# A change to a kernel

A Trainium2 kernel in raw Bass. Each change is traced through the code before it is run; then its result is given, and at the end why.

## The inputs

From the reference program:

~~~python
kernel_name = 'mk_flamingo_gated_d4_seqx_r8_96be85'
~~~

The reference program's inputs, by name, type and shape:

~~~text
x: float32 [4, 256, 256]
ctx_1024: float32 [4, 256, 128]
g_xattn: float32 [4]
g_ffn: float32 [4]
L0_xattn_Wq: float32 [128, 128]
L0_xattn_bq: float32 [128]
L0_xattn_Wk: float32 [128, 128]
L0_xattn_bk: float32 [128]
L0_ffn_gate_w: float32 [64, 256]
L0_ffn_w_gate: float32 [64, 256, 128]
L0_ffn_w_up: float32 [64, 256, 128]
L0_ffn_w_down: float32 [64, 128, 256]
L1_xattn_in_proj_w: float32 [256, 128]
L1_xattn_conv_w: float32 [256, 4]
L1_xattn_conv_b: float32 [256]
L1_xattn_x_proj_w: float32 [40, 256]
L1_xattn_dt_proj_w: float32 [256, 8]
L1_xattn_dt_proj_b: float32 [256]
L1_xattn_A_log: float32 [256, 16]
L1_xattn_D: float32 [256]
L1_ffn_A: float32 [64, 16, 256]
L1_ffn_B: float32 [64, 256, 16]
L1_ffn_W: float32 [256, 256]
L1_ffn_bias: float32 [256]
L2_xattn_Wq: float32 [256, 2048]
L2_xattn_Wk: float32 [128, 2048]
L2_xattn_Wv: float32 [128, 2048]
L2_xattn_Wo: float32 [2048, 256]
L2_xattn_gq: float32 [128]
L2_xattn_gk: float32 [128]
L2_ffn_Wr: float32 [8, 256]
L2_ffn_Wg: float32 [8, 176, 256]
L2_ffn_Wu: float32 [8, 176, 256]
L2_ffn_Wd: float32 [8, 256, 176]
L2_ffn_Wsg: float32 [352, 256]
L2_ffn_Wsu: float32 [352, 256]
L2_ffn_Wsd: float32 [256, 352]
L3_xattn_in_proj_w: float32 [256, 128]
L3_xattn_conv_w: float32 [256, 1, 4]
L3_xattn_conv_b: float32 [256]
L3_xattn_x_proj_w: float32 [40, 256]
L3_xattn_dt_proj_w: float32 [256, 8]
L3_xattn_dt_proj_b: float32 [256]
L3_xattn_A_log: float32 [256, 16]
L3_xattn_D: float32 [256]
L3_ffn_gate_w: float32 [32, 256]
L3_ffn_Wg: float32 [32, 256, 96]
L3_ffn_Wu: float32 [32, 256, 96]
L3_ffn_Wd: float32 [32, 96, 256]
L3_ffn_cWg: float32 [16, 256, 128]
L3_ffn_cWu: float32 [16, 256, 128]
L3_ffn_cWd: float32 [16, 128, 256]
~~~

## The kernel

This version passes the check below. Parts that the changes do not touch are left out, as marked.

~~~python
from contextlib import ExitStack
import concourse.bass as bass
from concourse import mybir
F32 = mybir.dt.float32
BF16 = mybir.dt.bfloat16
I32 = mybir.dt.int32
U32 = mybir.dt.uint32
ALU = mybir.AluOpType
ACT = mybir.ActivationFunctionType
AX_X = mybir.AxisListType.X
ds = bass.ds
P = 128
B, S, D = 4, 256, 256
C = 128
T = B * S
NT = T // P
HD = D // P
TPB = S // P
HALF = 512
# ... lines 20 to 41 left out
def flamingo_kernel(nc, A, out):
    with ExitStack() as ctx:
# ... lines 44 to 48 left out
        bank = [ctx.enter_context(nc.psum_tensor(f"bank{i}", [P, HALF], F32)) for i in range(8)]
# ... lines 50 to 53 left out
        ident = sb("ident", [P, P])
        stats = sb("stats", [P, NT, 6])
        moments = sb("moments", [P, NT, 2])
        var_eps = sb("var_eps", [P, NT])
        rstd = sb("rstd", [P, NT])
        minus_half = sb("minus_half", [P, NT])
        gates = sb("gates", [P, 2, LAYERS])
        tanh_g = sb("tanh_g", [P, 2, LAYERS])
        arena = sb("arena", [P, ARENA])
        def area(at, *shape):
            n = 1
            for k in shape:
                n *= k
            assert at + n <= ARENA, (at, n)
            v = arena[:, at:at + n]
            if len(shape) == 2:
                v = v.rearrange("p (a b) -> p a b", a=shape[0])
            elif len(shape) == 3:
                v = v.rearrange("p (a b c) -> p a b c", a=shape[0], b=shape[1])
            return v
        s_dve = sem("s_dve")
        s_act = sem("s_act")
        s_pool = sem("s_pool")
        ctx_rows = y[:, :, 0:C]
        wqk_rows = sb("wqk_rows", [P, 2, C])
        gw_rows = sb("gw_rows", [64, D])
        wqkT = sb("wqkT", [P, 2, P])
        gwT = sb("gwT", [P, HD, 64])
        bqk = sb("bqk", [P, 2])
        s_ld_ctx = sem("s_ld_ctx")
        s_ld_w0 = sem("s_ld_w0")
        s_ld_x = sem("s_ld_x")
        s_ld_g = sem("s_ld_g")
        s_const = sem("s_const")
        s_prep_t = sem("s_prep_t")
        s_prep = sem("s_prep")
        s_gate = sem("s_gate")
        N_W0 = 5
        prep_groups = [
            ([ctx_rows[:, i, :] for i in range(4)], ctxT[:, 0:512]),
            ([ctx_rows[:, i, :] for i in range(4, 8)], ctxT[:, 512:1024]),
            ([wqk_rows[:, i, :] for i in range(2)], wqkT[:, :, :].rearrange("p a b -> p (a b)")),
            ([gw_rows[:, h * P:(h + 1) * P] for h in range(HD)], gwT[:, :, :].rearrange("p a b -> p (a b)")),
        ]
        def prep_sp(sp):
            sp.dma_start(ctx_rows, A["ctx_1024"].rearrange("b (h p) c -> p (b h) c", p=P)).then_inc(s_ld_ctx, 16)
            sp.dma_start(wqk_rows[:, 0, :], A["L0_xattn_Wq"]).then_inc(s_ld_w0, 16)
            sp.dma_start(wqk_rows[:, 1, :], A["L0_xattn_Wk"]).then_inc(s_ld_w0, 16)
# ... lines 102 to 109 stand in the diff
            link = pool_link
            link(nc.gpsimd.memset(ident[:, :], 0.0))
# ... lines 112 to 126 stand in the diff
                for src in blocks:
                    rows = src.shape[0]
# ... lines 129 to 138 stand in the diff
        s_rstd = sem("s_rstd")
        s_y = sem("s_y")
        s_yT_t = sem("s_yT_t")
        s_yT = sem("s_yT")
        norms = {"n": 0, "t": 0}
        def norm_dve(dve, k):
            for i in range(NT):
                last = nc.vector.bn_stats(stats[:, i, :], x[:, i, :])
            dve_link(last)
            for i in range(NT):
                last = nc.vector.bn_aggr(moments[:, i, :], stats[:, i, :])
            dve_link(last)
            nc.vector.tensor_scalar(var_eps[:, :], moments[:, :, 1], EPS, None, ALU.add).then_inc(s_var, 1)
            dve.wait_ge(s_rstd, k + 1)
            for i in range(NT):
                nc.vector.tensor_scalar(y[:, i, :], x[:, i, :], moments[:, i, 0:1], rstd[:, i:i + 1],
                                        ALU.subtract, ALU.mult).then_inc(s_y, 1)
        def norm_pool(pool, k):
            pool.wait_ge(s_var, k + 1)
            nc.gpsimd.tensor_tensor(rstd[:, :], var_eps[:, :], minus_half[:, :], ALU.pow).then_inc(s_rstd, 1)
        def norm_pe(pe, k, t):
            for j in range(NT // 2):
                pe.wait_ge(s_y, NT * k + 2 * j + 2)
                m = t * NT // 2 + j
                if m >= 2:
                    pe.wait_ge(s_yT, m - 1)
                for h in range(HD):
                    for i in range(2):
                        last = nc.tensor.transpose(bank[m % 2][:, (2 * h + i) * P:(2 * h + i + 1) * P],
                                                   y[:, 2 * j + i, h * P:(h + 1) * P], ident[:, :])
                last.then_inc(s_yT_t, 1)
        def norm_act(act, t):
            for j in range(NT // 2):
                m = t * NT // 2 + j
                act.wait_ge(s_yT_t, m + 1)
                nc.scalar.copy(yT[:, :, 2 * j * P:(2 * j + 2) * P],
                               bank[m % 2][:, :].rearrange("p (h n) -> p h n", h=HD)).then_inc(s_yT, 1)
        SSM = ("L1_xattn_", "L3_xattn_")
        DI, DS, DR, DC = 256, 16, 8, 4
        HC = DI // P
        NB = 4
        GB = DS // NB
        GROUPS = B * GB * HC
        PAD = 4 + S
        bc_rows = nc.dram_tensor("bc_rows", [2, B, 2 * DS, S], F32, kind="Internal").ap()
        ssm_y = sb("ssm_y", [P, 2, B, HC, S])
        at = SSM_AT
        ssm_delta = area(at, HC, T); at += HC * T
# ... lines 187 to 196 left out
        ssm_pad = area(at, HC * B, PAD); at += HC * B * PAD
        ssm_v = area(at, HC, T); at += HC * T
# ... lines 199 to 202 left out
        ssm_w = ssm_v
# ... lines 204 to 210 left out
        conv_w = sb("conv_w", [P, 2, HC, DC])
        ssm_par = sb("ssm_par", [P, 3, 2, HC])
# ... lines 213 to 216 left out
        s_sp_pad = sem("s_sp_pad")
        s_sp_v = sem("s_sp_v")
        s_sp_u = sem("s_sp_u")
        s_sp_dblp = sem("s_sp_dblp")
        s_sp_dbl = sem("s_sp_dbl")
        s_sp_bc = sem("s_sp_bc")
        s_sp_dtp = sem("s_sp_dtp")
        s_sp_e = sem("s_sp_e")
        s_sp_done = sem("s_sp_done")
        s_A = sem("s_A")
        s_ssm_B = [sem(f"s_ssm_B{r}") for r in range(2)]
        s_ssm_C = [sem(f"s_ssm_C{r}") for r in range(2)]
        s_ssm_decay = sem("s_ssm_decay")
        s_ssm_in = sem("s_ssm_in")
        s_ssm_go = sem("s_ssm_go")
        s_ssm_h = sem("s_ssm_h")
        s_ssm_hC = sem("s_ssm_hC")
        s_ssm_sum = sem("s_ssm_sum")
        s_ssm_y = sem("s_ssm_y")
        s_ssm_red = sem("s_ssm_red")
        s_ssm_red_y = sem("s_ssm_red_y")
        ssm_part = sb("ssm_part", [P, S])
        prep_groups += [
            ([win_rows[:, m, c, :] for m in range(2) for c in range(HC)], winT[:, :, :].rearrange("p a b -> p (a b)")),
            ([xp_rows[:, m, c * P:(c + 1) * P] for m in range(2) for c in range(HC)],
             xpT[:, :, :].rearrange("p a b -> p (a b)")),
            ([dt_rows[:, m, c, :] for m in range(2) for c in range(HC)], dtT[:, :, :].rearrange("p a b -> p (a b)")),
        ]
        def ssm_loads_sp(sp):
            for m, name in enumerate(SSM):
                loads = [
                    (win_rows[:, m, :, :], A[name + "in_proj_w"].rearrange("(c p) k -> p c k", p=P)),
                    (xp_rows[:, m, :], A[name + "x_proj_w"]),
                    (dt_rows[:, m, :, :], A[name + "dt_proj_w"].rearrange("(c p) r -> p c r", p=P)),
                    (conv_w[:, m, :, :], A[name + "conv_w"].rearrange("(c p) k -> p c k" if m == 0 else "(c p) a k -> p c (a k)", p=P)),
                    (ssm_par[:, 0, m, :], A[name + "conv_b"].rearrange("(c p) -> p c", p=P)),
                    (ssm_par[:, 1, m, :], A[name + "dt_proj_b"].rearrange("(c p) -> p c", p=P)),
                    (ssm_par[:, 2, m, :], A[name + "D"].rearrange("(c p) -> p c", p=P)),
                    (ssm_A[:, m, :, :], A[name + "A_log"].rearrange("(c p) n -> p c n", p=P)),
                ]
                for dst, src in loads:
                    sp.dma_start(dst, src).then_inc(s_ld_ssm, 16)
        def ssm_A_act(act):
            act.wait_ge(s_ld_ssm, 16 * 16)
            flat = ssm_A[:, :, :, :].rearrange("p m c n -> p (m c n)")
            act_link(nc.scalar.activation(flat, flat, ACT.Exp))
            nc.scalar.mul(flat, flat, -1.0).then_inc(s_A, 1)
        def ssm_bank(i):
            return bank[4 + i]
        def ssm_in_pe(pe, m):
            if m:
# ... lines 268 to 273 stand in the diff
                                     start=True, stop=True).then_inc(s_sp_xin, 1)
        def ssm_in_act(act, m):
            if m:
                act.wait_ge(s_ssm_sum, GROUPS)
                act.wait_ge(s_ssm_y, B * HC)
            for c in range(HC):
                for h in range(2):
# ... lines 281 to 286 stand in the diff
        def ssm_in_dve(dve, m):
            if m:
                dve.wait_ge(s_ssm_sum, GROUPS)
# ... lines 290 to 309 stand in the diff
                for c in range(HC):
                    last = nc.tensor.matmul(ssm_bank(h)[0:DR + 2 * DS, :], xpT[:, HC * m + c, :],
                                            ssm_u[:, c, h * HALF:(h + 1) * HALF], start=(c == 0), stop=(c == HC - 1))
                last.then_inc(s_sp_dblp, 1)
            pe.wait_ge(s_sp_dbl, 2 * m + 2)
            for c in range(HC):
                for h in range(2):
                    nc.tensor.matmul(ssm_bank(2 * c + h)[:, :], dtT[:, HC * m + c, :],
                                     x_dbl[0:DR, h * HALF:(h + 1) * HALF], start=True, stop=True).then_inc(s_sp_dtp, 1)
        def ssm_dt_act(act, m):
            for h in range(2):
                act.wait_ge(s_sp_dblp, 2 * m + h + 1)
                if m:
                    act.wait_ge(s_sp_bc, 16)
                nc.scalar.copy(x_dbl[:, h * HALF:(h + 1) * HALF], ssm_bank(h)[0:DR + 2 * DS, :]).then_inc(s_sp_dbl, 1)
            for c in range(HC):
                for h in range(2):
                    cols = slice(h * HALF, (h + 1) * HALF)
                    act.wait_ge(s_sp_dtp, 4 * m + 2 * c + h + 1)
                    bias = ssm_par[:, 1, m, c:c + 1]
                    nc.scalar.activation(ssm_lin[:, c, cols], ssm_bank(2 * c + h)[:, :], ACT.Relu, bias=bias)
                    act_link(nc.scalar.activation(ssm_e[:, c, cols], ssm_bank(2 * c + h)[:, :], ACT.Abs, bias=bias))
                    nc.scalar.activation(ssm_e[:, c, cols], ssm_e[:, c, cols], ACT.Exp, scale=-1.0).then_inc(s_sp_e, 1)
        def ssm_bc_sp(sp, m):
            sp.wait_ge(s_sp_dbl, 2 * m + 2)
            sp.dma_start(bc_rows[m].rearrange("b n l -> n b l"),
                         x_dbl[DR:, :].rearrange("n (b l) -> n b l", b=B)).then_inc(s_sp_bc, 16)
        def ssm_dt_dve(dve, m, c):
            V = nc.vector
            e, s, w, t, lin, u = (z[:, c, :] for z in (ssm_e, ssm_s, ssm_w, ssm_delta, ssm_lin, ssm_u))
            dve.wait_ge(s_sp_e, 4 * m + 2 * c + 2)
            dve_link(V.tensor_scalar(t, e, 2.0, None, ALU.add))
            dve_link(V.reciprocal(t, t))
            dve_link(V.tensor_tensor(s, e, t, ALU.mult))
            dve_link(V.tensor_tensor(w, s, s, ALU.mult))
            dve_link(V.tensor_scalar(t, w, 1.0 / 13.0, None, ALU.mult))
            for k in (11, 9, 7, 5, 3):
                dve_link(V.scalar_tensor_tensor(out=t, in0=t, scalar=1.0 / k, in1=w, op0=ALU.add, op1=ALU.mult))
            dve_link(V.scalar_tensor_tensor(out=t, in0=t, scalar=1.0, in1=s, op0=ALU.add, op1=ALU.mult))
            dve_link(V.scalar_tensor_tensor(out=t, in0=t, scalar=2.0, in1=lin, op0=ALU.mult, op1=ALU.add))
            V.tensor_tensor(s, t, u, ALU.mult)
            dve_link(V.tensor_scalar(ssm_y[:, m, :, c, :], u.rearrange("p (b l) -> p b l", b=B),
                                     ssm_par[:, 2, m, c:c + 1], None, ALU.mult))
            if c < HC - 1:
                return
            V.memset(ssm_decay.rearrange("p a (n l) -> p (a n) l", l=S)[:, :, 0:1], 0.0).then_inc(s_sp_done, 1)
        def ssm_load_sp(sp, m, b, g):
# ... lines 357 to 363 left out
            for k, (dst, sems) in enumerate(((ssm_B, s_ssm_B), (ssm_C, s_ssm_C))):
                src = bc_rows[m][ds(b, 1), k * DS + g * NB:k * DS + (g + 1) * NB, :].rearrange("a n l -> a (n l)")
                sp.dma_start(dst[:, g % 2, :], src.to_broadcast([P, NB * S])).then_inc(sems[g % 2], 16)
# ... lines 367 to 444 left out
        s_z_x = sem("s_z_x")
        def gated_act(act, m, k):
            for b in range(B):
                act.wait_ge(s_y, NT * k + TPB * (b + 1))
                nc.scalar.activation(z_gate[:, TPB * b:TPB * (b + 1), :], y[:, TPB * b:TPB * (b + 1), :],
                                     ACT.Silu).then_inc(s_z_silu, 1)
        def gated_dve(dve, m, k):
            norm_dve(dve, k)
            if m:
                dve.wait_ge(s_ssm_red_y, GROUPS)
            else:
                dve.wait_ge(s_ssm_y, B * HC)
            for b in range(B + 1):
                if b < B:
                    dve.wait_ge(s_z_silu, m * B + b + 1)
                    rows = z_gate[:, TPB * b:TPB * (b + 1), :]
                    nc.vector.tensor_tensor(rows, rows, ssm_y[:, m, b, :, :], ALU.mult).then_inc(s_z_prod, 1)
                if b:
                    dve.wait_ge(s_z_t, m * B + b)
                    rows = x[:, TPB * (b - 1):TPB * b, :].rearrange("p a n -> p (a n)")
                    nc.vector.scalar_tensor_tensor(out=rows, in0=bank[b % 2][:, :], scalar=tanh_g[:, 0, 2 * m + 1:2 * m + 2],
                                                   in1=rows, op0=ALU.mult, op1=ALU.add).then_inc(s_z_x, 1)
        def gated_pe(pe, m):
            for b in range(B):
                pe.wait_ge(s_z_prod, m * B + b + 1)
                if b >= 2:
                    pe.wait_ge(s_z_x, m * B + b - 1)
                for j in range(TPB):
                    for c in range(HC):
                        last = nc.tensor.transpose(bank[(b + 1) % 2][:, j * S + c * P:j * S + (c + 1) * P],
                                                   z_gate[:, TPB * b + c, j * P:(j + 1) * P], ident[:, :])
                last.then_inc(s_z_t, 1)
        att_q = area(0, T)
        att_k = area(T, T)
        att_e = area(2 * T, 2, TPB, S)
        att_T = area(2 * T + 2 * TPB * S, 2, TPB, S)
        att_top = sb("att_top", [P, 2, TPB])
        att_sum = sb("att_sum", [P, 2, TPB])
        att_inv = sb("att_inv", [P, 2, TPB])
        s_l0_qkp = sem("s_l0_qkp")
        s_l0_qk = sem("s_l0_qk")
        s_l0_energy = sem("s_l0_energy")
        s_l0_top = sem("s_l0_top")
        s_l0_exp = sem("s_l0_exp")
        s_l0_att = sem("s_l0_att")
        s_l0_attTp = sem("s_l0_attTp")
        s_l0_attT = sem("s_l0_attT")
# ... lines 492 to 516 stand in the diff
            if b >= 2:
                pe.wait_ge(s_l0_attT, b - 1)
            for j in range(TPB):
                for i in range(TPB):
                    last = nc.tensor.transpose(turned[:, j * S + i * P:j * S + (i + 1) * P],
                                               att_e[:, b % 2, i, j * P:(j + 1) * P], ident[:, :])
            last.then_inc(s_l0_attTp, 1)
            pe.wait_ge(s_l0_attT, b + 1)
            pe.wait_ge(s_yT, NT // 2)
            if b >= 2:
                pe.wait_ge(s_l0_x, b - 1)
            for i in range(TPB):
                for j in range(TPB):
                    last = nc.tensor.matmul(bank[b % 2][:, i * S:(i + 1) * S],
                                            yT[:, j, b * S + i * P:b * S + (i + 1) * P], att_T[:, b % 2, j, :],
                                            start=(j == 0), stop=(j == TPB - 1))
            last.then_inc(s_l0_out, 1)
        def l0x_act(act):
            for w in range(2):
                for h in range(2):
                    act.wait_ge(s_l0_qkp, 2 * w + h + 1)
                    dst = (att_q, att_k)[w][:, h * HALF:(h + 1) * HALF]
                    nc.scalar.activation(dst, bank[2 + 2 * w + h][:, :], ACT.Identity,
                                         bias=bqk[:, w:w + 1]).then_inc(s_l0_qk, 1)
            norm_act(act, 0)
            for b in range(B):
                act.wait_ge(s_l0_top, b + 1)
                if b >= 2:
                    act.wait_ge(s_l0_attTp, b - 1)
                for i in range(TPB):
# ... lines 547 to 555 stand in the diff
                act.wait_ge(s_l0_out, b - 1)
            nc.scalar.copy(att_T[:, b % 2, :, :].rearrange("p a b -> p (a b)"), bank[4 + b % 2][:, :]).then_inc(s_l0_attT, 1)
        def l0x_dve(dve):
# ... lines 559 to 564 stand in the diff
                    dve.wait_ge(s_l0_exp, TPB * (b - 1))
                nc.vector.tensor_reduce(att_top[:, b % 2, :], bank[2 + b % 2][:, :].rearrange("p (i n) -> p i n", i=TPB),
                                        AX_X, ALU.max, negate=True).then_inc(s_l0_top, 1)
                dve.wait_ge(s_l0_exp, TPB * (b + 1))
                dve_link(nc.vector.reciprocal(att_inv[:, b % 2, :], att_sum[:, b % 2, :]))
                for i in range(TPB):
# ... lines 571 to 576 stand in the diff
        def l0x_dve_add(dve, b):
            dve.wait_ge(s_l0_out, b + 1)
            if b == 0:
                dve.wait_ge(s_gate, 1)
            rows = x[:, TPB * b:TPB * (b + 1), :].rearrange("p a b -> p (a b)")
            nc.vector.scalar_tensor_tensor(out=rows, in0=bank[b % 2][:, :], scalar=tanh_g[:, 0, 0:1], in1=rows,
                                           op0=ALU.mult, op1=ALU.add).then_inc(s_l0_x, 1)
        E0, K0, CAP, F0 = 64, 8, 128, 128
        PAIRS = E0 // 2
        RING, TURN = 4, 8
        slot_token = nc.dram_tensor("slot_token", [CAP * E0, 1], I32, kind="Internal").ap()
        y_rows = nc.dram_tensor("y_rows", [T, D], F32, kind="Internal").ap()
        slot_out = nc.dram_tensor("slot_out", [CAP * E0, D], F32, kind="Internal").ap()
        at = 0
        f0_prob = area(at, NT, E0); at += NT * E0
        f0_left = area(at, NT, E0); at += NT * E0
        f0_eq = area(at, K0, E0); at += K0 * E0
        F0_W = at
        assert F0_W == F0_W_AT
        f0_wg = area(at, RING, 2, D); at += RING * 2 * D
        f0_wu = area(at, RING, 2, D); at += RING * 2 * D
        f0_wd = area(at, RING, 2, D); at += RING * 2 * D
        f0_xg = area(at, RING, 2, D); at += RING * 2 * D
        f0_xgT = area(at, RING, 2 * D); at += RING * 2 * D
        f0_sg = area(at, RING, 2 * P); at += RING * 2 * P
        f0_hT = area(at, RING, 2 * P); at += RING * 2 * P
        f0_act = area(at, 2 * P); at += 2 * P
        f0_ye = area(at, RING, 2 * D); at += RING * 2 * D
        F0_END = at
        GR = 3 * RING * 2
        f0_back = area(F0_W, GR, D)
        f0_mask = sb("f0_mask", [P, NT, E0], BF16)
        tri = sb("tri", [P, P], BF16)
        ones_b = sb("ones_b", [P, P], BF16)
        iota_e = sb("iota_e", [P, E0])
        token_id = sb("token_id", [P, NT], I32)
        zero_slots = sb("zero_slots", [P, E0], I32)
        slots = sb("slots", [P, E0], I32)
        f0_top = sb("f0_top", [P, NT])
        f0_sum = sb("f0_sum", [P, NT])
        f0_w = sb("f0_w", [P, NT, K0])
        f0_i = sb("f0_i", [P, NT, K0], U32)
        f0_if = sb("f0_if", [P, NT, K0])
        f0_pos = sb("f0_pos", [P, NT, K0])
        f0_ok = sb("f0_ok", [P, NT, K0])
        f0_loc = sb("f0_loc", [P, NT, K0])
        f0_put = sb("f0_put", [P, NT, K0], I32)
        f0_get = sb("f0_get", [P, NT, K0], I32)
# ... lines 625 to 658 left out
        def f0_weights_sp(sp):
            def load(n, r):
                for m, (dst, name) in enumerate(((f0_wg, "L0_ffn_w_gate"), (f0_wu, "L0_ffn_w_up"), (f0_wd, "L0_ffn_w_down"))):
# ... lines 662 to 665 left out
                    sp.dma_start(dst[:, r, :, :], src[:, ds(2 * n, 2), :]).then_inc(s_f0_w[r], 16)
# ... lines 667 to 703 left out
        def f0_pool(pool):
# ... lines 705 to 731 left out
            for m, (i, k) in enumerate(f0_order):
# ... lines 733 to 738 left out
        def f0_pe(pe):
            norm_pe(pe, 1, 1)
            pe.wait_ge(s_yT, NT)
# ... lines 742 to 762 left out
            def gate_up(n, r, m, tn):
# ... lines 764 to 767 left out
                for w, wt in enumerate((f0_wg, f0_wu)):
# ... lines 769 to 851 left out
        def f0_dve(dve):
# ... lines 853 to 873 left out
            for i in range(NT):
                dve_link(nc.vector.tensor_tensor(f0_eq, iota_e[:, :].unsqueeze(1).to_broadcast([P, K0, E0]),
                                                 f0_if[:, i, :].unsqueeze(2).to_broadcast([P, K0, E0]), ALU.is_equal))
                dve_link(nc.vector.tensor_tensor(
                    f0_eq, f0_eq, bank[3][:, i * E0:(i + 1) * E0].unsqueeze(1).to_broadcast([P, K0, E0]), ALU.mult))
                dve_link(nc.vector.tensor_reduce(f0_pos[:, i, :], f0_eq, AX_X, ALU.add))
            dve_link(nc.vector.tensor_scalar(f0_ok[:, :, :], f0_pos[:, :, :], float(CAP), None, ALU.is_lt))
            dve_link(nc.vector.tensor_tensor(f0_w[:, :, :], f0_w[:, :, :], f0_ok[:, :, :], ALU.mult))
            dve_link(nc.vector.tensor_scalar(f0_w[:, :, :], f0_w[:, :, :], tanh_g[:, 1, 0:1], None, ALU.mult))
            dve_link(nc.vector.tensor_scalar(f0_pos[:, :, :], f0_pos[:, :, :], float(CAP - 1), float(E0), ALU.min, ALU.mult))
            dve_link(nc.vector.tensor_tensor(f0_loc[:, :, :], f0_pos[:, :, :], f0_if[:, :, :], ALU.add))
            dve_link(nc.vector.tensor_copy(f0_get[:, :, :], f0_loc[:, :, :]))
            dve_link(nc.vector.tensor_scalar(f0_ok[:, :, :], f0_ok[:, :, :], -float(CAP * E0), float(CAP * E0),
                                             ALU.mult, ALU.add))
            nc.vector.tensor_tensor(f0_put[:, :, :], f0_loc[:, :, :], f0_ok[:, :, :], ALU.add).then_inc(s_f0_idx, 1)
            def mult(n, r, m):
                dve.wait_ge(s_f0_sg, n + 1)
                if not (isinstance(n, int) and n < RING):
                    dve.wait_ge(s_f0_d, n - (RING - 1))
                if not (isinstance(n, int) and n < 1):
                    dve.wait_ge(s_f0_h, n)
                nc.vector.scalar_tensor_tensor(out=f0_act, in0=f0_sg[:, r, :], scalar=1.0, in1=bank[2 + m][:, 0:2 * P],
                                               op0=ALU.add, op1=ALU.mult).then_inc(s_f0_act, 1)
                dve.wait_ge(s_f0_act, n + 1)
                nc.vector.scalar_tensor_tensor(out=f0_hT[:, r, :], in0=f0_act, scalar=0.5, in1=bank[2 + m][:, 2 * P:4 * P],
                                               op0=ALU.mult, op1=ALU.mult).then_inc(s_f0_h, 1)
            def evict(n, r, m, tn):
                dve.wait_ge(s_f0_d, n + 1)
                if not (isinstance(n, int) and n < RING):
                    dve.wait_ge(s_f0_st[r], tn * 16)
                nc.vector.tensor_copy(f0_ye[:, r, :], bank[4 + m][:, :]).then_inc(s_f0_ye, 1)
            for c in range(HC):
                ssm_dt_dve(dve, 0, c)
            for j in range(GB * HC):
                ssm_dve(dve, 0, 0, j)
            for n in range(TURN):
                mult(n, n % RING, n % 2)
                if n:
                    evict(n - 1, (n - 1) % RING, (n - 1) % 2, (n - 1) // RING)
            with dve.Fori(1, PAIRS // TURN) as i:
                for k in range(TURN):
                    mult(i * TURN + k, k % RING, k % 2)
                    evict(i * TURN + (k - 1), (k - 1) % RING, (k - 1) % 2, i * (TURN // RING) + (k - 1) // RING)
                    ssm_dve(dve, 0, i, k, pool=True)
            n = PAIRS - 1
            evict(n, n % RING, n % 2, n // RING)
            ssm_sum_dve(dve, 0, B - 1)
# ... lines 921 to 929 stand in the diff
                    dve.wait_ge(s_f0_back[m % GR // GB_ROWS], 16 * fetched)
                if m >= 2:
                    dve.wait_ge(s_f0_x, m - 1)
                nc.vector.scalar_tensor_tensor(out=x[:, i, :], in0=f0_back[:, m % GR, :], scalar=f0_w[:, i, k:k + 1],
                                               in1=x[:, i, :], op0=ALU.mult, op1=ALU.add).then_inc(s_f0_x, 1)
        A1, R1, K1 = 64, 16, 4
        AR = A1 * R1
        CH = AR // P
        l1_back_end = F0_W + GR * D
        l1_AT = area(l1_back_end, HD, AR)
        l1_BT = area(l1_back_end + 2048, CH, D)
        l1_raw = l1_back_end + 4096
        l1_Arows = area(l1_raw, CH, D)
        l1_Brows = area(l1_raw + 2048, HD, AR)
        l1_Wrows = area(0, HD, D)
        l1_WT = area(512, HD, D)
        l1_sq = area(l1_raw, AR)
        l1_mv = area(l1_raw + 1024, AR)
        l1_P = area(l1_raw + 2048, 2, AR)
        l1_free = F0_W + NT * S
        l1_PT = area(l1_free, 2, AR)
        l1_eq = area(l1_free + 2 * AR, K1 * A1)
        assert l1_free + 2 * AR + K1 * A1 <= l1_back_end
        l1_arrow = sb("l1_arrow", [P, A1])
        l1_top = sb("l1_top", [P, 8])
        l1_idx = sb("l1_idx", [P, 8], U32)
        l1_idxf = sb("l1_idxf", [P, 8])
        l1_mask = sb("l1_mask", [P, 2, A1])
        l1_v = sb("l1_v", [P, 2, R1])
        l1_bias = sb("l1_bias", [1, D])
        ones_row = sb("ones_row", [1, P])
        ones_col = sb("ones_col", [P, 1])
        s_l1_ld = sem("s_l1_ld")
        s_l1_pt = sem("s_l1_pt")
        s_l1_prep = sem("s_l1_prep")
        s_l1_vec = sem("s_l1_vec")
        s_l1_sq = sem("s_l1_sq")
        s_l1_mv = sem("s_l1_mv")
        s_l1_v = sem("s_l1_v")
        s_l1_P = sem("s_l1_P")
        s_l1_Pt = sem("s_l1_Pt")
        s_l1_PT = sem("s_l1_PT")
        s_l1_out = sem("s_l1_out")
        s_l1_x = sem("s_l1_x")
        s_ones = sem("s_ones")
        l1_groups = [([l1_Arows[:, 4 * q + i, h * P:(h + 1) * P] for i in range(4)], l1_AT[:, h, q * HALF:(q + 1) * HALF])
                     for h in range(HD) for q in range(2)]
# ... lines 977 to 991 left out
        def turn_pe(pe, groups, banks, written, copied, loads={}):
            for n, (blocks, dst) in enumerate(groups):
# ... lines 994 to 999 left out
                for src in blocks:
# ... lines 1001 to 1004 left out
        def turn_act(act, groups, banks, written, copied):
            for n, (blocks, dst) in enumerate(groups):
                act.wait_ge(written[0], written[1] + n + 1)
                nc.scalar.copy(dst, bank[banks[n % 2]][0:dst.shape[0], 0:dst.shape[1]]).then_inc(copied[0], 1)
# ... lines 1009 to 1013 left out
        def l1_pe(pe):
            norm_pe(pe, 3, 2)
            pe.wait_ge(s_yT, 3 * NT // 2)
# ... lines 1017 to 1027 left out
            for i in range(NT):
                if i + 1 < NT:
                    vectors(i + 1)
                dst = bank[i % 2][:, 0:D]
                if i >= 2:
                    pe.wait_ge(s_l1_x, i - 1)
                for h in range(HD):
                    nc.tensor.matmul(dst, yT[:, h, i * P:(i + 1) * P], l1_WT[:, h, :], start=(h == 0), stop=False)
                nc.tensor.matmul(dst, ones_row[0:1, :], l1_bias[0:1, :], start=False, stop=False)
# ... lines 1037 to 1044 left out
                for c in range(CH):
                    last = nc.tensor.matmul(dst, l1_PT[:, i % 2, c * P:(c + 1) * P], l1_BT[:, c, :],
# ... lines 1047 to 1189 left out
        def x_pe(pe):
            norm_pe(pe, 4, 3)
            pe.wait_ge(s_yT, 4 * NT // 2)
# ... lines 1193 to 1259 left out
            def step(i, k, b, first=False, final=False):
# ... lines 1261 to 1271 left out
                if not first:
# ... lines 1273 to 1282 left out
                if not first:
# ... lines 1284 to 1295 left out
            for k in range(HB):
                for b in range(B):
                    step(0, k, b, first=(k == 0 and b == 0))
# ... lines 1299 to 1310 left out
        def x_act(act):
# ... lines 1312 to 1356 left out
            def step(i, k, b, first=False, final=False, scan=True):
                h = i * HB + k
                s = i * (HB * B) + (k * B + b)
                if not first:
# ... lines 1361 to 1374 left out
            for k in range(HB):
                for b in range(B):
                    step(0, k, b, first=(k == 0 and b == 0), scan=False)
# ... lines 1378 to 1385 left out
        def x_dve(dve):
# ... lines 1387 to 1408 left out
            def step(i, k, b, first=False, final=False, scan=True):
# ... lines 1410 to 1431 left out
                if not first:
# ... lines 1433 to 1459 left out
            for k in range(HB):
                for b in range(B):
                    step(0, k, b, first=(k == 0 and b == 0), scan=False)
# ... lines 1463 to 1558 left out
        for raw, dst in ((g_raw_g, g_gT), (g_raw_u, g_uT)):
            for c in range(0, GC, 2):
                cols = sum(HD * g_rows[k] for k in (c, c + 1))
                g_groups.append(([raw[0:g_rows[k], k, h * P:(h + 1) * P] for k in (c, c + 1) for h in range(HD)],
                                 dst[:, c * D:c * D + cols]))
# ... lines 1564 to 1574 left out
        def g_sp(sp):
# ... lines 1576 to 1579 left out
            for dst, name, shared, loaded in ((g_raw_g, "Wg", "Wsg", s_g_ldg), (g_raw_u, "Wu", "Wsu", s_g_ldu)):
                sp.dma_start(dst[:, 0:RC, :], A["L2_ffn_" + name].rearrange("e f d -> (e f) d").rearrange(
                    "(c p) d -> p c d", p=P)).then_inc(loaded[0], 16)
                sp.dma_start(dst[:, RC:GC - 1, :], A["L2_ffn_" + shared][0:pad, :].rearrange("(c p) d -> p c d", p=P)
                             ).then_inc(loaded[0], 16)
                sp.dma_start(dst[0:FS2 - pad, GC - 1, :], A["L2_ffn_" + shared][pad:FS2, :]).then_inc(loaded[0], 16)
# ... lines 1586 to 1595 left out
        def g_pe(pe):
# ... lines 1597 to 1599 left out
            pe.wait_ge(s_yT, 5 * NT // 2)
# ... lines 1601 to 1606 left out
            def gate_up(t):
# ... lines 1608 to 1611 left out
                for w, wt in enumerate((g_gT, g_uT)):
# ... lines 1613 to 1760 left out
        s_e_back = [(s, 16 * len([m for m in range(NT * K0) if m % GR // GB_ROWS == g])) for g, s in enumerate(s_f0_back)]
        s_e_x = (s_f0_x, NT * K0)
        EL = 10
        def e_sp(sp):
            sp.dma_start(slot_token.rearrange("(p n) a -> p (n a)", p=P), zero_slots[:, :]).then_inc(s_e_zero[0], 16)
            wait(sp, s_g_x, 4)
            for dst, n, name in ((e_w, F3, "W"), (e_cw, F3S, "cW")):
                for w, kind in enumerate("gu"):
                    src = A["L3_ffn_" + name + kind].rearrange("e (h p) i -> p h e i", p=P)
                    for h in range(HD):
                        sp.dma_start(dst[:, :, h, w * n:(w + 1) * n], src[:, h, :, :]).then_inc(s_e_ld[0], 16)
# ... lines 1772 to 1810 left out
        def e_route_pe(pe):
            norm_pe(pe, 7, 5)
            pe.wait_ge(s_yT, 6 * NT // 2)
# ... lines 1814 to 1836 left out
        def e_pe(pe):
# ... lines 1838 to 1853 left out
            def gate_up(t, r, k):
# ... lines 1855 to 1859 left out
                for src, which, dst in ((e_w, e, to[:, :, 0:F3]), (e_cw, c, to[:, :, P:2 * P])):
                    for h in range(HD):
                        last = nc.tensor.matmul(dst, e_xgT[:, r, h * P:(h + 1) * P],
# ... lines 1863 to 2008 left out
                V.tensor_copy(e_ye[:, r, :], bank[6 + r % 2][:, 0:D]).then_inc(s_e_ye[0], 1)
            def step(t, k, turns):
                if not (static(t) and t >= TILES):
                    mult(t, k % 4)
                if not (static(t) and t < 2):
                    evict(t - 2, (k - 2) % 4, turns * (XR // 4) + (k - 2) // 4)
            e_steps(dve, step)
            for m in range(NT * K3):
                i, k = m // K3, m % K3
                if k == 0:
                    wait(dve, s_e_back[i], 16 * K3)
                if m:
                    wait(dve, s_e_x, m)
                V.scalar_tensor_tensor(out=x[:, i, :], in0=e_back[:, m, :], scalar=e_wk[:, i, k:k + 1],
                                       in1=x[:, i, :], op0=ALU.mult, op1=ALU.add).then_inc(s_e_x[0], 1)
        s_out = sem("s_out")
        def store_sp(sp):
            wait(sp, s_e_x, NT * K3)
            sp.dma_start(out.rearrange("b (h p) d -> p (b h) d", p=P), x[:, :, :]).then_inc(s_out, 16)
            sp.wait_ge(s_out, 16)
        dve_link, pool_link, act_link = Link(nc.vector, s_dve), Link(nc.gpsimd, s_pool), Link(nc.scalar, s_act)
        block = ctx.enter_context(nc.Block())
        @block.sync
        def _(sp):
            prep_sp(sp)
            f0_sp(sp)
            l1_loads_sp(sp)
            ssm_bc_sp(sp, 1)
            for g in range(GB):
                ssm_load_sp(sp, 1, 0, g)
            x_sp(sp)
            g_sp(sp)
            e_sp(sp)
            store_sp(sp)
        @block.gpsimd
        def _(pool):
            prep_pool(pool)
            f0_const_pool(pool)
            norm_pool(pool, 0)
            norm_pool(pool, 1)
            f0_pool(pool)
            norm_pool(pool, 2)
            norm_pool(pool, 3)
            l1_pool(pool)
            norm_pool(pool, 4)
            x_pool(pool)
            norm_pool(pool, 5)
            norm_pool(pool, 6)
# ... lines 2057 to 2068 stand in the diff
            l1_act(act)
            x_act(act)
            g_act(act)
            gated_act(act, 1, 6)
# ... lines 2073 to 2079 stand in the diff
            gated_dve(dve, 0, 2)
            l1_dve(dve)
            x_dve(dve)
            g_dve(dve)
            wait(dve, s_g_x, 4)
            gated_dve(dve, 1, 6)
# ... lines 2086 to 2093 stand in the diff
            ssm_dt_pe(pe, 1)
            l1_prep_pe(pe)
            gated_pe(pe, 0)
            l1_pe(pe)
            x_pe(pe)
            g_pe(pe)
            gated_pe(pe, 1)
            e_pe(pe)
_OUTS = [((B, S, D), 'float32')]
def kernel(**inputs):
    import numpy as _np
    import concourse.bacc as _bacc
    from concourse import mybir as _mybir
    from concourse.bass_utils import run_bass_kernel_spmd as _run
    nc = _bacc.Bacc("TRN2", target_bir_lowering=False, num_devices=1)
    arrays, args = {}, {}
    for name in inputs:
        a = _np.ascontiguousarray(inputs[name])
        arrays[f"in_{name}_dram"] = a
        args[name] = nc.dram_tensor(f"in_{name}_dram", a.shape, _mybir.dt.from_np(a.dtype), kind="ExternalInput").ap()
    outs = []
    for i, (shape, dtype) in enumerate(_OUTS):
        dt = _mybir.dt.from_np(_np.dtype(dtype))
        outs.append(nc.dram_tensor(f"out_{i}_dram", shape, dt, kind="ExternalOutput").ap())
    flamingo_kernel(nc, args, outs[0])
    r = _run(nc, [arrays], core_ids=[0])
    return r.results[0]["out_0_dram"]
~~~

## The check

Each version is built for the chip and then run in the instruction-level simulator with its race detector on. The run must end, and the outputs must be finite and agree with the reference within bounds. A version can fail by a data race, a semaphore race, a deadlock, NaN or inf, wrong values, a read of memory that it has not written, or a refusal by the build. The simulator fills memory that was never written with NaN and refuses most reads of bytes that still belong to an earlier tile.

## Change 1, to the kernel above

~~~diff
--- before.py
+++ after.py
@@ -102,8 +102,8 @@
             sp.dma_start(gw_rows[:, :], A["L0_ffn_gate_w"]).then_inc(s_ld_w0, 16)
             sp.dma_start(bqk[:, 0:1], A["L0_xattn_bq"].rearrange("(p a) -> p a", a=1)).then_inc(s_ld_w0, 16)
             sp.dma_start(bqk[:, 1:2], A["L0_xattn_bk"].rearrange("(p a) -> p a", a=1)).then_inc(s_ld_w0, 16)
+            sp.dma_start(x[:, :, :], A["x"].rearrange("b (h p) d -> p (b h) d", p=P)).then_inc(s_ld_x, 16)
             ssm_loads_sp(sp)
-            sp.dma_start(x[:, :, :], A["x"].rearrange("b (h p) d -> p (b h) d", p=P)).then_inc(s_ld_x, 16)
             sp.dma_start(gates[:, 0, :], A["g_xattn"].rearrange("(a n) -> a n", a=1).to_broadcast([P, LAYERS])).then_inc(s_ld_g, 16)
             sp.dma_start(gates[:, 1, :], A["g_ffn"].rearrange("(a n) -> a n", a=1).to_broadcast([P, LAYERS])).then_inc(s_ld_g, 16)
         def prep_pool(pool):
@@ -112,15 +112,18 @@
             nc.gpsimd.affine_select(out=ident[:, :], in_=ident[:, :], compare_op=ALU.not_equal, fill=1.0, base=0,
                                     pattern=[[-1, P]], channel_multiplier=1).then_inc(s_const, 1)
             nc.gpsimd.memset(minus_half[:, :], -0.5).then_inc(s_const, 1)
-        def prep_pe(pe):
-            pe.wait_ge(s_const, 2)
-            for n, (blocks, dst) in enumerate(prep_groups):
+        def prep_pe(pe, first, last_group):
+            if first == 0:
+                pe.wait_ge(s_const, 2)
+            for n in range(first, last_group):
+                blocks, dst = prep_groups[n]
                 if n == 0:
                     pe.wait_ge(s_ld_ctx, 16)
                 if n == 2:
                     pe.wait_ge(s_ld_w0, 16 * N_W0)
                 if n == 4:
                     pe.wait_ge(s_ld_ssm, 16 * 16)
+                    pe.wait_ge(s_yT, NT // 2)
                 if n >= 2:
                     pe.wait_ge(s_prep, n - 1)
                 at = 0
@@ -129,10 +132,12 @@
                     last = nc.tensor.transpose(bank[n % 2][0:src.shape[1], at:at + rows], src, ident[0:rows, 0:rows])
                     at += rows
                 last.then_inc(s_prep_t, 1)
-        def prep_act(act):
-            for n, (blocks, dst) in enumerate(prep_groups):
+        def prep_act(act, first, last_group):
+            for n in range(first, last_group):
+                blocks, dst = prep_groups[n]
                 act.wait_ge(s_prep_t, n + 1)
                 nc.scalar.copy(dst, bank[n % 2][0:dst.shape[0], 0:dst.shape[1]]).then_inc(s_prep, 1)
+        def gate_act(act):
             act.wait_ge(s_ld_g, 32)
             nc.scalar.activation(tanh_g[:, :, :], gates[:, :, :], ACT.Tanh).then_inc(s_gate, 1)
         s_var = sem("s_var")
@@ -268,6 +273,7 @@
                 pe.wait_ge(s_ssm_y, B * HC)
                 pe.wait_ge(s_f0_ye, PAIRS)
             pe.wait_ge(s_prep, len(prep_groups))
+            pe.wait_ge(s_l0_qk, 4)
             for c in range(HC):
                 for h in range(2):
                     nc.tensor.matmul(ssm_bank(2 * c + h)[:, :], winT[:, HC * m + c, :], ctxT[:, h * HALF:(h + 1) * HALF],
@@ -281,6 +287,7 @@
                     act.wait_ge(s_sp_xin, 4 * m + 2 * c + h + 1)
                     nc.scalar.copy(ssm_pad[:, 4 * c + 2 * h:4 * c + 2 * h + 2, DC - 1:DC - 1 + S],
                                    ssm_bank(2 * c + h)[:, :].rearrange("p (b l) -> p b l", b=2)).then_inc(s_sp_pad, 1)
+        def ssm_u_act(act, m):
             for c in range(HC):
                 act.wait_ge(s_sp_v, HC * m + c + 1)
                 nc.scalar.activation(ssm_u[:, c, :], ssm_v[:, c, :], ACT.Silu).then_inc(s_sp_u, 1)
@@ -290,20 +297,21 @@
             else:
                 dve.wait_ge(s_ld_ssm, 16 * 16)
             dve_link(nc.vector.memset(ssm_pad[:, :, 0:DC - 1], 0.0))
-            for c in range(HC):
-                dve.wait_ge(s_sp_pad, 4 * m + 2 * c + 2)
-                v = ssm_v[:, c, :].rearrange("p (b l) -> p b l", b=B)
-                for k in range(DC):
-                    tap = ssm_pad[:, B * c:B * (c + 1), k:k + S]
-                    if k == 0:
-                        dve_link(nc.vector.tensor_scalar(v, tap, conv_w[:, m, c, 0:1], ssm_par[:, 0, m, c:c + 1],
-                                                         ALU.mult, ALU.add))
+        def ssm_conv_dve(dve, m, c, taps):
+            dve.wait_ge(s_sp_pad, 4 * m + 2 * c + 2)
+            v = ssm_v[:, c, :].rearrange("p (b l) -> p b l", b=B)
+            for k in taps:
+                tap = ssm_pad[:, B * c:B * (c + 1), k:k + S]
+                if k == 0:
+                    dve_link(nc.vector.tensor_scalar(v, tap, conv_w[:, m, c, 0:1], ssm_par[:, 0, m, c:c + 1],
+                                                     ALU.mult, ALU.add))
+                else:
+                    last = nc.vector.scalar_tensor_tensor(out=v, in0=tap, scalar=conv_w[:, m, c, k:k + 1], in1=v,
+                                                          op0=ALU.mult, op1=ALU.add)
+                    if k < DC - 1:
+                        dve_link(last)
                     else:
-                        last = nc.vector.scalar_tensor_tensor(out=v, in0=tap, scalar=conv_w[:, m, c, k:k + 1], in1=v,
-                                                              op0=ALU.mult, op1=ALU.add)
-                        if k < DC - 1:
-                            dve_link(last)
-                last.then_inc(s_sp_v, 1)
+                        last.then_inc(s_sp_v, 1)
         def ssm_dt_pe(pe, m):
             pe.wait_ge(s_sp_u, HC * (m + 1))
             for h in range(2):
@@ -492,25 +500,33 @@
         s_l0_out = sem("s_l0_out")
         s_l0_x = sem("s_l0_x")
         def l0x_pe(pe):
-            pe.wait_ge(s_sp_pad, 4)
+            pe.wait_ge(s_prep, 4)
             for w in range(2):
                 for h in range(2):
                     nc.tensor.matmul(bank[2 + 2 * w + h][:, :], wqkT[:, w, :], ctxT[:, h * HALF:(h + 1) * HALF],
                                      start=True, stop=True).then_inc(s_l0_qkp, 1)
+            pe.wait_ge(s_l0_qk, 4)
+            l0x_pe_energy(pe, 0)
+            l0x_pe_energy(pe, 1)
             norm_pe(pe, 0, 0)
-            pe.wait_ge(s_l0_qk, 4)
+            prep_pe(pe, 4, len(prep_groups))
+            ssm_in_pe(pe, 0)
+            pe.wait_ge(s_sp_pad, 4)
             for b in range(B):
-                energy = bank[2 + b % 2]
                 if b >= 2:
-                    pe.wait_ge(s_l0_exp, TPB * (b - 1))
-                for i in range(TPB):
-                    last = nc.tensor.matmul(energy[:, i * S:(i + 1) * S],
-                                            att_q[:, b * S + i * P:b * S + (i + 1) * P], att_k[:, b * S:(b + 1) * S],
-                                            start=True, stop=True)
-                last.then_inc(s_l0_energy, 1)
+                    l0x_pe_energy(pe, b)
                 if b >= 1:
                     l0x_pe_out(pe, b - 1)
             l0x_pe_out(pe, B - 1)
+        def l0x_pe_energy(pe, b):
+            energy = bank[2 + b % 2]
+            if b >= 2:
+                pe.wait_ge(s_l0_exp, TPB * (b - 1))
+            for i in range(TPB):
+                last = nc.tensor.matmul(energy[:, i * S:(i + 1) * S],
+                                        att_q[:, b * S + i * P:b * S + (i + 1) * P], att_k[:, b * S:(b + 1) * S],
+                                        start=True, stop=True)
+            last.then_inc(s_l0_energy, 1)
         def l0x_pe_out(pe, b):
             turned = bank[4 + b % 2]
             pe.wait_ge(s_l0_att, b + 1)
@@ -547,9 +563,14 @@
                     nc.scalar.activation(att_e[:, b % 2, i, :], bank[2 + b % 2][:, i * S:(i + 1) * S], ACT.Exp,
                                          bias=att_top[:, b % 2, i:i + 1],
                                          accum_out=att_sum[:, b % 2, i:i + 1]).then_inc(s_l0_exp, 1)
+                if b == 0:
+                    prep_act(act, 4, len(prep_groups))
+                    ssm_in_act(act, 0)
                 if b >= 1:
                     l0x_act_turn(act, b - 1)
             l0x_act_turn(act, B - 1)
+            ssm_u_act(act, 0)
+            ssm_A_act(act)
         def l0x_act_turn(act, b):
             act.wait_ge(s_l0_attTp, b + 1)
             if b >= 2:
@@ -559,6 +580,7 @@
             dve.wait_ge(s_ld_x, 16)
             dve.wait_ge(s_prep, 2)
             norm_dve(dve, 0)
+            ssm_in_dve(dve, 0)
             for b in range(B):
                 dve.wait_ge(s_l0_energy, b + 1)
                 if b >= 2:
@@ -571,6 +593,7 @@
                     last = nc.vector.tensor_scalar(att_e[:, b % 2, i, :], att_e[:, b % 2, i, :],
                                                    att_inv[:, b % 2, i:i + 1], None, ALU.mult)
                 last.then_inc(s_l0_att, 1)
+                ssm_conv_dve(dve, 0, b // 2, range(2 * (b % 2), 2 * (b % 2) + 2))
                 if b >= 1:
                     l0x_dve_add(dve, b - 1)
             l0x_dve_add(dve, B - 1)
@@ -921,9 +944,11 @@
             for m, (i, k) in enumerate(f0_order):
                 if m == 0:
                     ssm_in_dve(dve, 1)
-                if m == 6:
+                    for c in range(HC):
+                        ssm_conv_dve(dve, 1, c, range(DC))
+                if m == 14:
                     ssm_dt_dve(dve, 1, 0)
-                if m == 30:
+                if m == 36:
                     ssm_dt_dve(dve, 1, 1)
                 if m % GB_ROWS == 0:
                     fetched = min(GB_ROWS, NT * K0 - m) + GB_ROWS * (m // GR)
@@ -2057,12 +2082,12 @@
             e_pool(pool)
         @block.scalar
         def _(act):
-            prep_act(act)
-            ssm_A_act(act)
-            ssm_in_act(act, 0)
+            prep_act(act, 0, 4)
+            gate_act(act)
             l0x_act(act)
             f0_act_eng(act)
             ssm_in_act(act, 1)
+            ssm_u_act(act, 1)
             ssm_dt_act(act, 1)
             l1_prep_act(act)
             gated_act(act, 0, 2)
@@ -2073,7 +2098,6 @@
             e_act(act)
         @block.vector
         def _(dve):
-            ssm_in_dve(dve, 0)
             l0x_dve(dve)
             f0_dve(dve)
             dve.wait_ge(s_f0_x, NT * K0)
@@ -2086,8 +2110,7 @@
             e_dve(dve)
         @block.tensor
         def _(pe):
-            prep_pe(pe)
-            ssm_in_pe(pe, 0)
+            prep_pe(pe, 0, 4)
             l0x_pe(pe)
             f0_pe(pe)
             ssm_in_pe(pe, 1)
~~~

### Trace

1. The diff, in order.
 - prep_sp: the x load goes ahead of the 16 SSM loads (s_ld_x, s_ld_ssm).
 - prep_pe and prep_act take a group range. Group 4 also waits s_yT 4. The tanh becomes gate_act.
 - ssm_in_pe adds a wait on s_l0_qk 4 (banks 4 to 7).
 - ssm_u_act is split off ssm_in_act. ssm_conv_dve is split off ssm_in_dve and takes taps.
 - l0x_pe: the wait is now s_prep 4. Energies 0 and 1 come early, then norm, prep groups 4 to 6, ssm_in_pe, and the wait on s_sp_pad 4.
 - l0x_act: prep 4 to 6 and ssm_in_act after the b=0 exps, with ssm_u_act and ssm_A_act at the end.
 - l0x_dve: ssm_in_dve after norm, two taps per b.
 - f0_dve: conv(1) at m=0, dt at m=14 and m=36. The block bodies follow suit.

2. Loads. s_ld_x has one DMA and its wait is 16. s_ld_ssm has 16 DMAs and is waited only at 256, the full total. All use their own semaphores, so swapping issue order changes no meaning, even though DMAs do not complete in order.

3. Prep groups 0 to 3 on PE. Banks are 0,1,0,1. n=2 waits s_prep 1 and n=3 waits s_prep 2, each being the evacuation of the same bank. Then `pe.wait_ge(s_prep, 4)` precedes the q/k matmuls into banks 2,3,4,5. wqkT (group 2) and ctxT (groups 0, 1) are covered by it. Bias bqk is read by ACT. The PE waited s_ld_w0 80 before group 2, and ACT follows s_l0_qkp, so the load is ordered.

4. Energies 0 and 1. PE waits s_l0_qk 4, so banks 2 to 5 are drained and att_q and att_k are written. Energy 0 goes to bank 2, energy 1 to bank 3. `if b >= 2` skips the exp wait, and no earlier reader remains on these banks. The semaphore s_l0_energy becomes 1 and 2.

5. norm_pe(0,0). Does it overwrite a prep bank still being read? Groups 2 and 3 used banks 0 and 1, and s_prep 4 has passed. j=0 waits s_y 2, j=1 s_y 4, j=2 s_y 6 with s_yT 1, j=3 s_y 8 with s_yT 2. These are met by DVE and ACT as traced below.

6. Prep groups 4 to 6. Group 4 uses bank 0, last written by norm j=2 and read under s_yT 3. Group 5 uses bank 1, norm j=3, s_yT 4. The added `pe.wait_ge(s_yT, NT // 2)` is 4, covering both. Group 5 waits s_prep 4 and group 6 waits s_prep 5, which is group 4's copy out of bank 0. Sizes are unchanged.

7. ssm_in_pe(0). It waits s_prep 7, then s_l0_qk 4, and writes banks 4 to 7. Banks 4 and 5 held w=1 k projections, drained by s_l0_qk 4. Then PE waits s_sp_pad 4, so banks 4 to 7 are drained before `turned = bank[4 + b % 2]` in out(0). out(0) accumulates in bank 0, whose last user was group 6, drained by s_prep 7. Bank 1 was drained by s_prep 6. Energy 2 waits s_l0_exp 2, so bank 2's exps are done. The DVE max preceded them by s_l0_top 1.

8. ACT order against PE and DVE. After four prep copies, gate_act waits only on the gate DMAs. The q/k copies wait s_l0_qkp 1 to 4, already issued. norm_act waits s_yT_t 1 to 4. b=0 waits s_l0_top 1, from energy 1. Then prep_act waits s_prep_t 5 to 7, which PE gives after norm with no need of any attention result. ssm_in_act waits s_sp_xin 1 to 4. b=1 waits s_l0_top 2.

9. DVE order: norm needs s_ld_x, s_prep 2 and s_rstd 1 from Pool. ssm_in_dve waits s_ld_ssm 256. b=0: energy 1, max, exp 2, att 1, then conv c=0 taps 0,1 waiting s_sp_pad 2. Could that close a cycle? ACT has passed the b=0 exps and needs only PE, which is in prep or ssm_in and needs only s_prep from ACT. No cycle. b=1: energy 2, top 2, exp 4, att 2, taps 2,3, s_sp_v 1, then add(0) on s_l0_out 1. PE out(0) needs att 1 and attT 1. ACT gives attT 1 after the b=1 exps, with attTp 1. It closes.

10. Middle trip b=2: PE energy 2 follows out(0); exp 2 is long met. DVE waits energy 3, max, exp 6, conv c=1 taps 0,1 (s_sp_pad 4), add(1) on out 2. ACT b=2 waits top 3 and attTp 1. out(1) needs attT 2, given in ACT's b=2 turn. b=3: taps 2,3 give s_sp_v 2. The last out(3) needs att 4 and attT 4. ACT's final turn gives attT 4, then ssm_u_act waits s_sp_v 1 and 2, both reached with nothing further from ACT.

11. Split conv chain. Taps 0, 1, 2 each end in dve_link and tap 3 increments s_sp_v. `range(2*(b%2), 2*(b%2)+2)` gives 0,1 / 2,3 with c = 0,0,1,1. Tap 2 reads v written by tap 1, which was linked; the Link body is left out, but the same calls sit between the same taps. The four taps per c remain in order. The pad memset is linked before tap 0, and ACT writes columns from DC-1, disjoint from it.

12. Early y write. ctx_rows is y's first half. Before, DVE also sat behind s_sp_pad 4, hence s_prep 7; that order is now gone. The printed readers of ctx_rows are groups 0 and 1 only, and `dve.wait_ge(s_prep, 2)` covers them. wqk_rows and gw_rows are their own tensors. Declarations of win_rows, xp_rows and dt_rows are left out; they are now read after att_q, att_k, y and yT are written. If they shared those bytes, this would fail. No printed line shows that, and nothing can be decided from it.

13. Arena: attention takes 0 to 4096. ssm_pad and ssm_v come after SSM_AT, whose value is left out. They are now live beside attention. ssm_u already had to survive attention in the old order, and ssm_delta, ssm_pad and ssm_v are allotted by the same running `at`. An intermediate reset would lie in the unseen lines.

14. ssm_A_act later: it negates ssm_A in place and raises s_A once. ACT runs it before f0_act_eng, so the ACT consumers keep their order. ssm_u is written before s_sp_u 2, which ssm_dt_pe waits on. No old wait disappears with the move: ssm_par as bias is still behind s_ld_ssm 256.

15. m=1 part. ssm_in_dve(1) then conv for both c waits s_sp_pad 6 and 8, then gives s_sp_v 3 and 4. ACT does ssm_in_act(1), ssm_u_act(1), ssm_dt_act(1) in the former order. ssm_dt_dve at m=14 and m=36, within 0 to 63, waits s_sp_e 6 and 8. They depend on PE and ACT, which need no f0_x from these late points on the printed lines. Neither bank 4 to 7 nor ssm_e gains a printed new writer in the gap.

16. Weighing. Every reused bank has a drain wait and the three engines advance without a cycle. The riskiest new access is group 4's transpose into bank 0 during the norm evacuation, closed by `pe.wait_ge(s_yT, NT // 2)`. The next is the out(0) transposes into bank 4, closed by `pe.wait_ge(s_sp_pad, 4)`. Hidden aliasing of the SSM weight rows is the remaining doubt. The forecast is that the version should pass.

Verdict before the run: it passes the check (chance of passing: 82 in 100).

### Result

The version passed the check.

## Why change 1 passed

A near version failed with a data race:

~~~text
RaceCondition: Single-core race (core 0)
READ(wqkT) without proper synchronization with prior op WRITE(wqkT) which is Activation instruction #3, but this READ is only synchronized with Activation instructions through #2.
Prior Instruction I-2317 : ACT TensorCopy wait:S[s_prep_t]>=3 out=[dt.float32@wqkT_set:[[256, 128], [1, 256]]] in=[dt.float32@bank0_set:[[512, 128], [1, 256]]]  update:S[s_prep]++1
Current Instruction I-7602 :  PE Matmult out=[dt.float32@bank2_set:[[512, 128], [1, 512]]] in=[dt.float32@ctxT_set:[[1024, 128], [1, 512]], dt.float32@wqkT_set:[[256, 128], [1, 128]]] start_tensor_calc=True stop_tensor_calc=True tile_size=(128, 128) tile_position=(0, 0)  update:S[s_l0_qkp]++1
~~~

From that version to this one:

~~~diff
--- before.py
+++ after.py
@@ -501,4 +501,5 @@
         s_l0_x = sem("s_l0_x")
         def l0x_pe(pe):
+            pe.wait_ge(s_prep, 4)
             for w in range(2):
                 for h in range(2):
@@ -508,5 +509,4 @@
             l0x_pe_energy(pe, 0)
             l0x_pe_energy(pe, 1)
-            pe.wait_ge(s_prep, 4)
             norm_pe(pe, 0, 0)
             prep_pe(pe, 4, len(prep_groups))
~~~

The easiest break is in `l0x_pe`. Its q/k matmuls read `wqkT`, which ACT fills with the third `prep_act` copy, and the four-group prep on PE never waits for that copy. `if n >= 2: pe.wait_ge(s_prep, n - 1)` gives 1 for group 2 and 2 for group 3, so PE has seen only the two `ctxT` copies.

The line `pe.wait_ge(s_prep, 4)` before the `wqkT` matmuls closes this. The kernel before change 1 was protected earlier: `ssm_in_pe(pe, 0)` ran before `l0x_pe` and waited `pe.wait_ge(s_prep, len(prep_groups))`, which is all seven copies. Its later `pe.wait_ge(s_sp_pad, 4)` implied the same, because ACT issued the pad copies after all of prep.

The near version has the `s_prep` wait after the first two energies instead. Its message names the result: ACT `TensorCopy` I-2317, which waits `s_prep_t` >= 3, writes `wqkT`. PE `Matmult` I-7602 into bank2 reads it "only synchronized with Activation instructions through #2". That 2 is group 3's wait.

The deciding rule comes from the message and the code: a PE read of what ACT wrote needs a wait that covers that very write, such as one that reaches its increment or that of a later ACT copy. The Trainium skill's overview agrees that engines synchronize only through semaphores.

Later reuse also holds. `pe.wait_ge(s_yT, NT // 2)` (4) guards banks 0 and 1, and `pe.wait_ge(s_sp_pad, 4)` guards banks 4 to 7.

On a chip. No chip run of this version is shown, and a pass in the simulator leaves that open.

The trace in hindsight. The forecast was right. Step 3 decided the point that the near version breaks: it counted waits 1 and 2 for groups 2 and 3, then put `pe.wait_ge(s_prep, 4)` before the q/k matmuls and named `wqkT`. Step 16 ranked bank 0 reuse as riskiest, though the near version's failure was at step 3's wait. 

Steps 12 and 13 rested on left-out lines (where the SSM weight rows live, the value of `SSM_AT`), and step 11 on the unseen `Link` body. The pass settles these for the simulator: no race or wrong value came from row aliasing, arena overlap or the split conv chain. It also settles the cross-engine order in steps 8 to 10, which did not deadlock.

To carry over. When prep work is split and a consumer moves earlier, count which increment of the copying engine each operand needs and the highest one the reader has already waited for. A bank-reuse wait such as `n - 1` stops short of the last copies.
